# Four attention-and-MLP layers over four batches of 256 tokens

A Trainium2 kernel in raw Bass, and a series of changes to it. Each change is traced through the code, then its result is given.

Five engines run separate instruction streams, and counted semaphores order them. The sync engine loads weights, passing per-head weights through the four slots of `ring`. The Tensor engine writes products and transposes into the eight banks of `ps`, ScalarE and VectorE read them out, and Pool computes norm powers, bias rows, low-order parts and the accumulated row `vacc`. VectorE adds each result into `x` (in layer 0's attention into `x0`) and increments `rows_done`, whose counts follow the list `UPDATES`, so `rows_before(phase)` marks where a phase may begin. Layer 2's buffers `KC` and `VC` lie in `arena` and are cleared by Pool during layer 1's MLP.

## The inputs

The reference program's inputs, by name, type and shape:

~~~text
x: float32 [4, 256, 256]
ctx_2048: float32 [4, 64, 256]
mask_BxS2_ik0: int32 [4, 64]
mask_BxS2_bf1: bool [4, 64]
L0_xattn_q_w: float32 [256, 256]
L0_xattn_q_b: float32 [256]
L0_xattn_kv_w: float32 [256, 512]
L0_xattn_kv_b: float32 [512]
L0_xattn_out_w: float32 [256, 256]
L0_xattn_out_b: float32 [256]
L0_xattn_postnorm_w: float32 [256]
L0_xattn_mlp_w1: float32 [256, 1024]
L0_xattn_mlp_b1: float32 [1024]
L0_xattn_mlp_w2: float32 [1024, 256]
L0_xattn_mlp_b2: float32 [256]
L1_xattn_ln1_scale: float32 [256]
L1_xattn_ln1_offset: float32 [256]
L1_xattn_wq1: float32 [256, 2048]
L1_xattn_bq1: float32 [2048]
L1_xattn_wk1: float32 [256, 2048]
L1_xattn_bk1: float32 [2048]
L1_xattn_wv1: float32 [256, 2048]
L1_xattn_bv1: float32 [2048]
L1_xattn_wo1: float32 [2048, 256]
L1_xattn_bo1: float32 [256]
L1_xattn_bias_k1: float32 [1, 1, 16, 128]
L1_xattn_bias_v1: float32 [1, 1, 16, 128]
L1_xattn_ln2_scale: float32 [256]
L1_xattn_ln2_offset: float32 [256]
L1_xattn_wq2: float32 [256, 2048]
L1_xattn_bq2: float32 [2048]
L1_xattn_wk2: float32 [256, 2048]
L1_xattn_bk2: float32 [2048]
L1_xattn_wv2: float32 [256, 2048]
L1_xattn_bv2: float32 [2048]
L1_xattn_wo2: float32 [2048, 256]
L1_xattn_bo2: float32 [256]
L1_xattn_bias_k2: float32 [1, 1, 16, 128]
L1_xattn_bias_v2: float32 [1, 1, 16, 128]
L1_xattn_ln_mlp_scale: float32 [256]
L1_xattn_ln_mlp_offset: float32 [256]
L1_xattn_w_fc1: float32 [256, 1024]
L1_xattn_b_fc1: float32 [1024]
L1_xattn_w_fc2: float32 [1024, 256]
L1_xattn_b_fc2: float32 [256]
L2_xattn_ln1_w: float32 [256]
L2_xattn_ln1_b: float32 [256]
L2_xattn_q_w: float32 [256, 256]
L2_xattn_q_b: float32 [256]
L2_xattn_k_w: float32 [256, 256]
L2_xattn_k_b: float32 [256]
L2_xattn_v_w: float32 [256, 256]
L2_xattn_v_b: float32 [256]
L2_xattn_cproj_w: float32 [256, 256]
L2_xattn_cproj_b: float32 [256]
L2_xattn_ln2_w: float32 [256]
L2_xattn_ln2_b: float32 [256]
L2_xattn_fc_w: float32 [256, 1024]
L2_xattn_fc_b: float32 [1024]
L2_xattn_proj_w: float32 [1024, 256]
L2_xattn_proj_b: float32 [256]
L3_xattn_ln1_scale: float32 [256]
L3_xattn_ln1_offset: float32 [256]
L3_xattn_wq1: float32 [256, 2048]
L3_xattn_bq1: float32 [2048]
L3_xattn_wk1: float32 [256, 2048]
L3_xattn_bk1: float32 [2048]
L3_xattn_wv1: float32 [256, 2048]
L3_xattn_bv1: float32 [2048]
L3_xattn_wo1: float32 [2048, 256]
L3_xattn_bo1: float32 [256]
L3_xattn_bias_k1: float32 [1, 1, 16, 128]
L3_xattn_bias_v1: float32 [1, 1, 16, 128]
L3_xattn_ln2_scale: float32 [256]
L3_xattn_ln2_offset: float32 [256]
L3_xattn_wq2: float32 [256, 2048]
L3_xattn_bq2: float32 [2048]
L3_xattn_wk2: float32 [256, 2048]
L3_xattn_bk2: float32 [2048]
L3_xattn_wv2: float32 [256, 2048]
L3_xattn_bv2: float32 [2048]
L3_xattn_wo2: float32 [2048, 256]
L3_xattn_bo2: float32 [256]
L3_xattn_bias_k2: float32 [1, 1, 16, 128]
L3_xattn_bias_v2: float32 [1, 1, 16, 128]
L3_xattn_ln_mlp_scale: float32 [256]
L3_xattn_ln_mlp_offset: float32 [256]
L3_xattn_w_fc1: float32 [256, 1024]
L3_xattn_b_fc1: float32 [1024]
L3_xattn_w_fc2: float32 [1024, 256]
L3_xattn_b_fc2: float32 [256]
~~~

## The kernel

This version passes the check below. Parts that the changes do not touch are left out, as marked.

~~~python
import numpy as np
from contextlib import ExitStack
import concourse.bass as bass
from concourse import mybir
F32 = mybir.dt.float32
F32R = mybir.dt.float32r
I32 = mybir.dt.int32
U8 = mybir.dt.uint8
ACT = mybir.ActivationFunctionType
ALU = mybir.AluOpType
AX = mybir.AxisListType
P = 128
D = 256
DH = D // P
B = 4
S = 256
C = 64
TOK = B * S
TILES = TOK // P
H = 16
PAIRS = H // 2
HD = 16
HK = 128
F = 1024
FT = F // P
KEYS0 = S + C
VO = HD + 1
MASKED = -1.0e30
WIDTH = 4 * D + 1
RING = 4
WO = 3 * D + 1
VT0 = 5
ATTN = [("L1", 1), ("L1", 2), ("L3", 1), ("L3", 2)]
COLS = {}
def _col(name, n):
    COLS[name] = (sum(w for _, w in COLS.values()), n)
# ... lines 37 to 59 left out
NCOLS = sum(w for _, w in COLS.values())
ROWS = ["L0_out_b", "L0_mlp_b2", "L1_b_fc2", "L2_cproj_b", "L2_proj_b", "L3_b_fc2"]
UPDATES = [("L0", TILES), ("M0", B), ("T0", TILES), ("T1", TILES), ("M1", B),
           ("L2", TILES), ("M2", B), ("T2", TILES), ("T3", TILES), ("M3", B)]
def rows_before(phase):
    n = 0
    for name, k in UPDATES:
        if name == phase:
            return n
        n += k
    return n
# ... lines 71 to 77 left out
def build(nc, t):
    ctx = ExitStack()
    with ctx:
        def sb(name, shape, dt=F32):
            return ctx.enter_context(nc.sbuf_tensor(name, shape, dt))
        def sem(name):
            return ctx.enter_context(nc.semaphore(name))
# ... lines 85 to 98 left out
        def overlay(name, shape, dt):
            with nc.sbuf_tensor(name, shape, dt) as tile:
                return tile
        arena_r = overlay("arena_r", [P, 16384], F32R)
        arena = sb("arena", [P, 16384])
        A = arena[:, 0:8192].rearrange("p (d g r s k) -> p d g r s k", d=DH, g=2, r=PAIRS, s=4)
        VW = arena[:, 8192:16384].rearrange("p (b r n) -> p b r n", b=B, r=PAIRS)
# ... lines 106 to 114 left out
        HL = sb("HL", [P, DH, 2, KEYS0 + S], F32R)
# ... lines 116 to 119 left out
        PN = H * C + H
        prob = sb("prob", [P, 2, PN])
        wq = sb("wq", [P, 2, 2, D], F32R)
        VT = sb("VT", [P, 2, B * C])
        u = sb("u", [P, 2, D])
        vpart = sb("vpart", [P, 2, D])
        KC = arena[:, 9728:13824].rearrange("p (m b n) -> p m b n", m=4, b=B)
        VC = arena[:, 13824:14912].rearrange("p (b r e c) -> p b r e c", b=B, r=PAIRS, e=2)
# ... lines 128 to 144 left out
        KT = split_a[:, 0:4 * B * C].rearrange("p (k c n) -> p k c n", k=2, c=2)
# ... lines 146 to 169 left out
        ps = ctx.enter_context(nc.psum_tensor("ps", [P, 8, 512], F32))
# ... lines 171 to 207 left out
        k_ready = sem("k_ready")
        k_rest = sem("k_rest")
        v_ready = sem("v_ready")
        g_ready = sem("g_ready")
        u_ready = sem("u_ready")
        wq_ready = sem("wq_ready")
        vpart_ready = sem("vpart_ready")
        vacc_ready = sem("vacc_ready")
        crow_ps = sem("crow_ps")
        crow_ready = sem("crow_ready")
        a_ps = sem("a_ps")
        a_act = sem("a_act")
        vw_ps = sem("vw_ps")
        vw_act = sem("vw_act")
        vw_dve = sem("vw_dve")
        z_ready = sem("z_ready")
        zT_ps = sem("zT_ps")
        h_ready = sem("h_ready")
        s_ps = sem("s_ps")
        s_used = sem("s_used")
        s_half = sem("s_half")
        sub_half = sem("sub_half")
        e_half = sem("e_half")
        p_half = sem("p_half")
        e_ready = sem("e_ready")
        rinv_ready = sem("rinv_ready")
        p_ready = sem("p_ready")
        pT_ps = sem("pT_ps")
        pT_act = sem("pT_act")
        o_ps = sem("o_ps")
        rows_done = sem("rows_done")
        kc_step = sem("kc_step")
        kc_clear = sem("kc_clear")
        q_ps = sem("q_ps")
        q_ready = sem("q_ready")
        pv_ps = sem("pv_ps")
        on_ready = sem("on_ready")
# ... lines 245 to 248 left out
        zm_ready = sem("zm_ready")
        zmT_ps = sem("zmT_ps")
        hm_ready = sem("hm_ready")
        hH_step = sem("hH_step")
        hs_ready = sem("hs_ready")
        w_step = sem("w_step")
        w_split = sem("w_split")
        hidH_ready = sem("hidH_ready")
        hidL_ready = sem("hidL_ready")
        f1_ps = sem("f1_ps")
        hid_ready = sem("hid_ready")
        f2_ps = sem("f2_ps")
        dve_step = sem("dve_step")
        def col(name, i=0, n=1):
            at = COLS[name][0] + i
            return cols[:, at:at + n]
        PASSES = ((0, 0), (0, 1), (1, 0))
        HALF = H // 2 * C
        def up_slot(l, b, f):
            if l == 2 and b == 0:
                bank, half = ((2, 4, 5, 6)[f // 2], f % 2)
            else:
                bank, half = f // 2, f % 2
            return ps[:, bank, half * 256:(half + 1) * 256]
        TURN_M = ((7, 7), (5, 5), (4, 2), (5, 5))
        def turn_bank(l, b):
            return TURN_M[l][b] if b < 2 else 4
        JOBS = [("kc", m) for m in range(4)] + [("vc", b) for b in range(B)]
        NJ = len(JOBS)
        def step0(n):
            quad, s = n // 4, n % 4
            return quad // 4, 2 * (quad % 4) + s % 2, s // 2
        def last_step0(pair):
            return 4 * (pair // 2) + 2 + pair % 2
        def v0_out(b, j):
            bank = 4 + j if b == 0 and j < 2 else 6
            return ps[:, bank, 256:512]
        block = ctx.enter_context(nc.Block())
        SEQ = (0, 1, 3, 4)
        @block.sync
        def _(sp):
            sp.dma_start(w0, t["w0"]).then_inc(in_base, 16)
            sp.dma_start(kinT[:, :, 0, :], t["kinT"][:, :, 0, :]).then_inc(in_base, 16)
            sp.dma_start(cols[:, :], t["cols"]).then_inc(in_vec, 16)
            sp.dma_start(copies_f, t["copies"]).then_inc(in_vec, 16)
            sp.dma_start(mask_i[:, :], t["mask_i"]).then_inc(in_vec, 16)
            sp.dma_start(mask_u[:, :], t["mask_u"]).then_inc(in_vec, 16)
            sp.dma_start(bo[:, :, :], t["bo"]).then_inc(in_vec, 16)
            sp.dma_start(arena[:, 10752:11264].rearrange("p (d n) -> p d n", d=DH), t["vw0"]).then_inc(in_vw0, 16)
            sp.dma_start(kinT[:, :, 1:B, :], t["kinT"][:, :, 1:B, :]).then_inc(in_kin, 16)
            sp.dma_start(ctxT[:, :, :, :], t["ctxT"]).then_inc(in_w0, 16)
            sp.dma_start(ow0, t["ow0"]).then_inc(in_w0, 16)
            sp.dma_start(x[:, :, :], t["x"]).then_inc(in_w0, 16)
            sp.dma_start(brow[:, :, :], t["brow"]).then_inc(in_w0, 16)
            def load_mlp(l):
                if l > 0:
                    sp.wait_ge(rows_done, rows_before(f"M{l - 1}") + B)
                sp.dma_start(w1[:, :, :], t["w1"][l]).then_inc(in_w1, 16)
                sp.dma_start(w2[:, :, :], t["w2"][l]).then_inc(in_w2, 16)
            def load_keys(a):
                if a >= 2:
                    sp.wait_ge(wq_ready, (a - 1) * H)
                sp.dma_start(lnb[:, a % 2, :, 0:D], t["lnb"][a]).then_inc(in_ln, 16)
                for h in range(H):
                    n = a * H + h
                    if n >= RING:
                        sp.wait_ge(vw_ps, n - RING + 1)
                        sp.wait_ge(vpart_ready, n - RING + 1)
                    sp.dma_start(ring[:, n % RING, :], t["heads"][a, h]).then_inc(in_ring[n % RING], 16)
            load_mlp(0)
            load_keys(0)
            load_mlp(1)
            load_keys(1)
            sp.wait_ge(vw_ps, 2 * H)
            sp.wait_ge(vpart_ready, 2 * H)
            sp.dma_start(wp2, t["wp2"]).then_inc(in_l2, 16)
            sp.dma_start(vw2, t["vw2"]).then_inc(in_l2, 16)
            sp.wait_ge(rows_done, rows_before("M1"))
            sp.dma_start(ctxD, t["ctxD"]).then_inc(in_l2, 16)
            load_mlp(2)
            sp.wait_ge(rows_done, rows_before("M2"))
            load_keys(2)
            load_mlp(3)
            load_keys(3)
            for b in range(B):
                sp.wait_ge(rows_done, rows_before("M3") + b + 1)
                sp.dma_start(t["out"][b], x[:, 2 * b:2 * b + 2, :]).then_inc(stored, 16)
            sp.wait_ge(stored, 16 * B)
        @block.gpsimd
        def _(pool):
            g = nc.gpsimd
            g.memset(ident[:, :], 0.0).then_inc(pool_set, 1)
            g.memset(ones[:, :], 1.0).then_inc(pool_set, 1)
            g.memset(e16q[:, :], 0.0).then_inc(pool_set, 1)
            g.memset(e48_f[:, :], 0.0).then_inc(pool_set, 1)
            g.memset(V0, 0.0).then_inc(pool_set, 1)
            pool.wait_ge(pool_set, 5)
            g.affine_select(out=ident[:, :], in_=ident[:, :], compare_op=ALU.not_equal, fill=1.0,
                            base=0, pattern=[[-1, P]], channel_multiplier=1).then_inc(pool_set, 1)
            g.memset(e16q[:, :].rearrange("p (q r) -> p q r", q=4)[:, :, HD:HD + 1], 1.0).then_inc(pool_set, 1)
            g.memset(e48_f[0:1, :].rearrange("p (q r) -> p q r", q=2)[:, :, 48:49], 1.0).then_inc(pool_set, 1)
            g.memset(lnb[:, :, 1, D:D + 1], 1.0).then_inc(pool_set, 1)
            pool.wait_ge(pool_set, 9)
            g.memset(neg_half[:, :], -0.5).then_inc(consts_ready, 1)
            pool.wait_ge(consts_ready, 1)
            def add_row(dst, n, name):
                g.tensor_tensor(dst[:, n, :], x[:, n, :], brow[:, ROWS.index(name), :], ALU.add).then_inc(xb_ready, 1)
            pool.wait_ge(in_vec, 80)
            def keys(a, heads):
                scale, shift = lnb[:, a % 2, 0, 0:D], lnb[:, a % 2, 1, 0:D]
                for h in heads:
                    n = a * H + h
                    k = n % 2
                    if h == 0:
                        pool.wait_ge(in_ln, 16 * (a + 1))
                        g.tensor_tensor(shift, shift, scale, ALU.subtract).then_inc(g_ready, 1)
                    pool.wait_ge(in_ring[n % RING], 16 * (n // RING + 1))
                    if n >= 2:
                        pool.wait_ge(wq_ready, n - 1)
                    g.tensor_tensor(u[:, k, :], ring[:, n % RING, 512:768], scale, ALU.mult).then_inc(u_ready, 1)
                    pool.wait_ge(vpart_ready, n + 1)
                    if h == 0:
                        if a > 0:
                            pool.wait_ge(crow_ps, a)
                        g.tensor_copy(vacc[:, :], vpart[:, k, :]).then_inc(vacc_ready, 1)
                    else:
                        pool.wait_ge(vacc_ready, n)
                        g.tensor_tensor(vacc[:, :], vacc[:, :], vpart[:, k, :], ALU.add).then_inc(vacc_ready, 1)
            def split_weights(l, j):
                c, high = j // 2, j % 2 == 0
# ... lines 379 to 383 left out
                if j == 0:
                    pool.wait_ge(in_w1, 16 * (l + 1))
                if j == 8:
                    pool.wait_ge(in_w2, 16 * (l + 1))
                if high:
                    g.tensor_copy(wH, w).then_inc(w_step, 1)
                else:
                    pool.wait_ge(w_step, 8 * l + c + 1)
                    g.tensor_tensor(wL, w, wH.bitcast(F32), ALU.subtract).then_inc(w_split, 1)
            def power(phase, i, width):
                n, k = norms_before(phase) + i, i % 2
                pool.wait_ge(var_ready, n + 1)
                g.tensor_tensor(rstd[:, k, 0:width], var[:, k, 0:width], neg_half[:, 0:width], ALU.pow)\
                    .then_inc(rstd_ready, 1)
            pool.wait_ge(in_w0, 16 * 4)
            for n in range(TILES * PAIRS):
                pool.wait_ge(rinv0_ready, n + 1)
                w = prob0[:, n % 4, :].rearrange("p (e c) -> p e c", e=2)
                g.tensor_tensor(w, w, rinv[:, n % 2, 0:2].unsqueeze(2).broadcast_to([P, 2, KEYS0]), ALU.mult)\
# ... lines 403 to 409 left out
            def first_norms(a):
                power(f"T{a}", 0, 1)
                power(f"T{a}", 1, 1)
            def tokens(a):
                for n in range(TILES):
# ... lines 415 to 417 left out
                    if n == 0:
                        pool.wait_ge(crow_ready, a + 1)
                    pool.wait_ge(z_ready, SEQ[a] * TILES + n + 1)
                    g.tensor_tensor(x[:, n, :], x[:, n, :], crow[:, :], ALU.add).then_inc(xb_ready, 1)
                    pool.wait_ge(rinv_ready, 8 * a + n + 1)
                    pm = prob[:, k, 0:HALF].rearrange("p (h c) -> p h c", c=C)
                    g.tensor_tensor(pm, pm, rinv[:, k, 0:H // 2].unsqueeze(2).broadcast_to([P, H // 2, C]), ALU.mult)\
# ... lines 425 to 430 left out
            def mlp_rows(l, name):
                for b in range(B):
                    if b + 2 < B:
                        power(f"M{l}", b + 2, 2)
                    for n in (2 * b, 2 * b + 1):
                        if l > 0:
                            pool.wait_ge(zm_ready, l * B + b + 1)
                        add_row(x, n, name)
                    for pair in range(FT // 2):
                        two = slice(2 * pair, 2 * pair + 2)
                        pool.wait_ge(hidH_ready, (l * B + b) * FT // 2 + pair + 1)
                        g.tensor_tensor(hidL[:, (b + 1) % 2, two, :], hid[:, (b + 1) % 2, two, :], hidH[:, b % 2, two, :].bitcast(F32),
                                        ALU.subtract).then_inc(hidL_ready, 1)
                    if l == 1 and b == 1:
                        pool.wait_ge(rows_done, rows_before("M1"))
                        g.memset(arena[:, 9728:14912], 0.0).then_inc(kc_step, 1)
                        pool.wait_ge(kc_step, 1)
                        g.memset(VC[0:C, :, :, 0, HD:VO], 1.0).then_inc(kc_clear, 1)
                        pool.wait_ge(kc_clear, 1)
                        g.memset(VC[C:P, :, :, 1, HD:VO], 1.0).then_inc(kc_clear, 1)
                        pool.wait_ge(kc_clear, 2)
            pool.wait_ge(xb_ready, TILES)
            mlp_rows(0, "L0_mlp_b2")
            keys(0, range(2))
            first_norms(0)
            keys(0, range(2, H))
            tokens(0)
            keys(1, range(2))
            first_norms(1)
            keys(1, range(2, H))
            tokens(1)
            mlp_rows(1, "L1_b_fc2")
            power("L2", 0, 1)
            power("L2", 1, 1)
            for n in range(TILES):
                if n + 2 < TILES:
                    power("L2", n + 2, 1)
                pool.wait_ge(z_ready, 2 * TILES + n + 1)
                add_row(x, n, "L2_cproj_b")
                if n >= 4:
# ... lines 471 to 485 left out
        def _(pe):
# ... lines 487 to 501 left out
            def turn_m(l, b):
                n, k = l * B + b, b % 2
                pe.wait_ge(zm_ready, n + 1)
                if b >= 1:
                    pe.wait_ge(hm_ready, n)
                for d in range(DH):
                    for u in range(2):
                        at = d * 256 + u * P
                        last = nc.tensor.transpose(ps[:, turn_bank(l, b), at:at + P],
                                                   z[:, k, u, d * P:(d + 1) * P], ident[:, :])
                last.then_inc(zmT_ps, 1)
            def up(l, b, fs):
                n, k = l * B + b, b % 2
                if fs[0] == 0:
                    pe.wait_ge(hs_ready, n + 1)
                    if b == 0:
                        pe.wait_ge(w_split, 8 * l + 4)
                for f in fs:
                    if b >= 1 and f % 2 == 0:
                        pe.wait_ge(hid_ready, (n - 1) * FT + f + 2)
                    block = slice(f * P, (f + 1) * P)
                    o = up_slot(l, b, f)
                    for d in range(DH):
                        mm(o, w1H[:, d, block], hH[:, k, d, :], start=(d == 0), stop=False)
                        mm(o, w1H[:, d, block], hL[:, k, d, :], start=False, stop=False)
                        last = mm(o, w1L[:, d, block], hH[:, k, d, :], start=False, stop=(d == 1))
                    last.then_inc(f1_ps, 1)
                    if f == FT // 2 - 1 and 1 <= b < B - 1:
                        turn_m(l, b + 1)
            def down(l, b):
# ... lines 532 to 534 left out
                else:
                    pe.wait_ge(rows_done, rows_before(f"M{l}") + b)
                for u in range(2):
                    at = slice(u * P, (u + 1) * P)
# ... lines 539 to 546 left out
            def attend0():
                N = TILES * PAIRS
# ... lines 549 to 603 left out
                def values(n):
# ... lines 605 to 613 left out
                    last.then_inc(pv0_ps, 1)
                def output(g):
                    if g == 0:
                        pe.wait_ge(in_w0, 16 * 4)
                    pe.wait_ge(o0_ready, 2 * (g // 2 + 1))
                    bank = 7 if g == TILES - 1 else 6
                    for d in range(DH):
                        last = mm(ps[:, bank, 256:512], oT0[:, g // 2 % 2, g % 2, d, :], ow0[:, d, :],
                                  start=(d == 0), stop=(d == 1))
                    last.then_inc(o_ps, 1)
# ... lines 624 to 633 left out
                for i in range(N + 4):
# ... lines 635 to 642 left out
                    if i >= 5 and i % 2 == 1:
                        if step == 1 and b < B:
                            pe.wait_ge(v0_ready, 3 * b + 3)
                        elif step in (5, 7) and b >= 1:
                            pe.wait_ge(rows_done, 2 * (b - 1) + (1 if step == 5 else 2))
                        elif step in (9, 13) and b + 1 < B:
                            pe.wait_ge(hl_ready, 4 * (b + 1) + (2 if step == 9 else 4))
# ... lines 650 to 666 left out
                        base(3)
                    elif step in (4, 6) and 1 <= b < B:
                        output(2 * (b - 1) + (0 if step == 4 else 1))
                    elif step in (8, 12) and b + 1 < B:
                        if step == 12:
                            pe.wait_ge(o0_ready, 2 * b + 1)
                        base(4 * (b + 1) + (1 if step == 8 else 3))
                    elif step in (10, 14) and b + 1 < B:
                        values_of(b + 1, 0 if step == 10 else 1)
                    if i == N - 1:
                        turn_m(0, 0)
                    elif i == N:
                        pe.wait_ge(p0_ready, N - 1)
                        up(0, 0, range(0, 4))
                    elif i == N + 1:
                        pe.wait_ge(p0_ready, N)
                        turn_m(0, 1)
                        up(0, 0, range(4, FT))
                output(TILES - 2)
                pe.wait_ge(hm_ready, 2)
                output(TILES - 1)
            def heads_kv(a, h):
                n = a * H + h
                k, w = n % 2, ring[:, n % RING, :]
                pe.wait_ge(in_ring[n % RING], 16 * (n // RING + 1))
                if h >= 2:
                    pe.wait_ge(k_rest, n - 1)
                    pe.wait_ge(v_ready, n - 1)
                for d in range(DH):
                    mm(ps[:, k, 0:B * C], w[:, d * P:(d + 1) * P], ctxT[:, 0, d, :], start=(d == 0), stop=(d == 1))
                for d in range(DH):
                    last = mm(ps[:, k, 256:512], w[:, 256 + d * P:256 + (d + 1) * P], ctxT[:, h % 2, d, :],
                              start=(d == 0), stop=(d == 1))
                last.then_inc(kv_ps, 1)
            def turn_z(tile, n, bank=7):
                k = tile % 2
                pe.wait_ge(z_ready, n + 1)
                if n >= 1:
                    pe.wait_ge(h_ready, n)
# ... lines 706 to 708 left out
            def keys(a, seq):
                l, i = ATTN[a]
                def products(h):
                    n = a * H + h
                    k = n % 2
                    pe.wait_ge(k_rest, n + 1)
                    pe.wait_ge(wq_ready, n + 1)
                    if n >= 2:
                        pe.wait_ge(a_act, n - 1)
                    for d in range(DH):
                        for p, (c, e) in enumerate(PASSES):
                            last = mm(ps[:, 2 + k, d * B * C:(d + 1) * B * C], wq[:, k, c, d * P:(d + 1) * P], KT[:, k, e, :],
                                      start=(p == 0), stop=(p == 2))
                    last.then_inc(a_ps, 1)
                    pe.wait_ge(v_ready, n + 1)
                    if h == 0:
                        pe.wait_ge(rows_done, rows_before(f"T{a}"))
                    if n >= 2:
                        pe.wait_ge(vw_act, n - 1)
                        pe.wait_ge(vw_dve, n - 1)
                    for g in range(2):
                        last = mm(ps[:, 4 + k, g * D:(g + 1) * D], VT[:, k, g * P:(g + 1) * P],
                                  ring[:, n % RING, WO:WO + D], start=True, stop=True)
                    last.then_inc(vw_ps, 1)
                for h in range(H):
                    if h >= 1 and h + 1 < H:
                        heads_kv(a, h + 1)
                    products(h)
                    if h == 0:
                        turn_z(0, seq * TILES, bank=6)
            def tokens(a, seq):
                base = seq * TILES
                pe.wait_ge(a_act, H * (a + 1))
                def constant_row():
                    pe.wait_ge(vacc_ready, H * (a + 1))
                    pe.wait_ge(vw_act, H * (a + 1))
                    pe.wait_ge(vw_dve, H * (a + 1))
                    mm(ps[:, 6, 0:D], ones[:, :], vacc[:, :], start=True, stop=False)
                    mm(ps[:, 6, 0:D], ones[0:1, :], bo[:, a, :], start=False, stop=True).then_inc(crow_ps, 1)
                def scores(g):
                    n, k, b = base + g, g % 2, g // 2
# ... lines 750 to 753 left out
                    for half in range(2):
                        cols_of = slice(4 * half, 4 * half + 4)
                        for d in range(DH):
                            last = mm(ps[:, half, :], hT[:, k, d, 0:P],
                                      A[:, d, b // 2, cols_of, sl, :].rearrange("p r s k -> p r (s k)"),
                                      start=(d == 0), stop=(d == 1))
                        last.then_inc(s_half if half == 0 else s_ps, 1)
                def turn_p(g):
                    n, k = base + g, g % 2
# ... lines 763 to 769 left out
                    last.then_inc(pT_ps, 1)
                def output(g):
                    n, k, b = base + g, g % 2, g // 2
                    pe.wait_ge(pT_act, n + 1)
                    if g == 0:
                        pe.wait_ge(crow_ready, a + 1)
                    else:
                        pe.wait_ge(rows_done, rows_before(f"T{a}") + g)
                    for c in range(PAIRS):
                        last = mm(ps[:, 6, 0:D], pT[:, k, c, :], VW[:, b, c, :], start=(c == 0), stop=(c == PAIRS - 1))
                    last.then_inc(o_ps, 1)
# ... lines 781 to 807 left out
            def attend2(seq):
                base = seq * TILES
                pe.wait_ge(rows_done, rows_before("L2"))
                pe.wait_ge(in_l2, 48)
                project()
# ... lines 813 to 837 left out
                def values(g):
# ... lines 839 to 844 left out
                    last.then_inc(pv_ps, 1)
                def output(g):
                    pe.wait_ge(oT_ready, g + 1)
                    for d in range(DH):
                        last = mm(ps[:, 3, 256:512], oT[:, g % 2, d, :], vw2[:, 1, d, :], start=(d == 0), stop=(d == 1))
                    last.then_inc(o_ps, 1)
# ... lines 851 to 870 left out
                for i in range(TILES + 3):
                    if 1 <= i <= TILES:
                        pe.wait_ge(s_used, base + i)
                    if i >= 3:
                        pe.wait_ge(on_ready, i - 2)
                    if i >= 4:
                        pe.wait_ge(rows_done, rows_before("L2") + i - 3)
                    if 2 <= i < TILES + 2:
                        values(i - 2)
                    if i >= 3:
                        output(i - 3)
                    if i < TILES:
                        scores(i)
                    if 1 <= i <= TILES:
                        turn_p(i - 1)
                    if i + 1 < TILES:
                        queries(i + 1)
                    if i == TILES - 1:
                        turn_m(2, 0)
                    elif i == TILES + 1:
                        pe.wait_ge(hid_ready, 2 * B * FT + 2)
                        turn_m(2, 1)
                        up(2, 0, range(4, FT))
                    if i < TILES + 2:
                        turns(i + 2, i - 2)
                    if i == TILES:
                        up(2, 0, range(0, 4))
            def mlp(l):
                base = l * B
                for i in range(1, B + 1):
                    if i == 1 and l == 2:
                        up(l, i, range(0, 6))
                        pe.wait_ge(rows_done, rows_before(f"M{l}"))
                        up(l, i, range(6, FT))
                    elif i < B:
                        up(l, i, range(FT))
                    elif l % 2 == 0:
                        pe.wait_ge(hid_ready, (base + B - 1) * FT + 4)
                        heads_kv(l, 0)
                        heads_kv(l, 1)
                    if i == 1:
                        pe.wait_ge(rows_done, rows_before(f"M{l}"))
                    down(l, i - 1)
            pe.wait_ge(in_base, 32)
            attend0()
            mlp(0)
            keys(0, 0)
            tokens(0, 0)
            keys(1, 1)
            tokens(1, 1)
            mlp(1)
            attend2(2)
            mlp(2)
# ... lines 924 to 942 left out
        def _(act):
            a_ = nc.scalar.activation
            def copy(out, in_, bias):
                if bias is None:
                    return a_(out, in_, ACT.Copy)
                return a_(out, in_, ACT.Identity, bias=bias)
            act.wait_ge(in_vec, 80)
            def base0(t):
                m, w = t // 2 % 2, t % 2
# ... lines 952 to 978 left out
            def exp0(n):
# ... lines 980 to 987 left out
                last.then_inc(p0_ready, 1)
            def values0(half):
                b, d = half // 2, half % 2
                act.wait_ge(pv0_ps, 4 * (half + 1))
                if b >= 2 and d == 0:
                    act.wait_ge(o_ps, 2 * (b - 1))
                a_(oT0[:, b % 2, :, d, :], ps[:, 6, 0:2 * P].rearrange("p (u n) -> p u n", u=2), ACT.Identity,
                   bias=col("L0_v_b", d)).then_inc(o0_ready, 1)
            def turned_o(n, bias, at):
                k = n % 2
                act.wait_ge(oT_ps, n + 1)
                for d in range(DH):
                    last = a_(oT[:, k, d, :], ps[:, 7, at + d * P:at + (d + 1) * P], ACT.Identity, bias=col(bias, d))
                last.then_inc(oT_ready, 1)
            MLP = (("L0_postnorm_w", "zero", "L0_mlp_b1", ACT.Gelu_apprx_tanh),
# ... lines 1003 to 1014 left out
            def gelus(l, b, fs):
                n = l * B + b
                _, _, bias, gelu = MLP[l]
                for f in fs:
                    if f % 2 == 0:
                        act.wait_ge(f1_ps, n * FT + f + 2)
                    a_(hid[:, (b + 1) % 2, f, :], up_slot(l, b, f), gelu, bias=col(bias, f)).then_inc(hid_ready, 1)
                    if f == FT // 2 - 1 and 1 <= b < B - 1:
                        turned_m(l, b + 1)
            N = TILES * PAIRS
# ... lines 1025 to 1032 left out
            for i in range(N + 4):
# ... lines 1034 to 1060 left out
                if i >= 11 and i % 8 == 3:
                    values0(i // 8 - 1)
            def plus_one(n, bank=7):
                act.wait_ge(zT_ps, n + 1)
                a_(hT[:, n % 2, :, 0:P], ps[:, bank, 0:D].rearrange("p (d n) -> p d n", d=DH), ACT.Identity,
                   bias=ones[:, 0:1]).then_inc(h_ready, 1)
            def scaled(n, scale, offset, bank=7):
                k = n % 2
                act.wait_ge(zT_ps, n + 1)
# ... lines 1070 to 1073 left out
            def mlp(l):
                for b in range(1, B):
                    if b >= 2:
                        act.wait_ge(f2_ps, l * B + b - 1)
                    gelus(l, b, range(FT))
            def keys(a, seq):
                l, i = ATTN[a]
                if a == 0:
                    act.wait_ge(kvd_ready, 1)
                for step in range(H + 1):
                    n = a * H + step
                    k = n % 2
                    if step < H:
                        act.wait_ge(kv_ps, n + 1)
                        if n >= 2:
                            act.wait_ge(a_ps, n - 1)
                        a_(KT[:, k, 0, :], ps[:, k, 0:B * C], ACT.Identity, bias=kvd[:, 0, n:n + 1]).then_inc(k_ready, 1)
                        if n >= 2:
                            act.wait_ge(vw_ps, n - 1)
                        a_(VT[:, k, :], ps[:, k, 256:512], ACT.Identity, bias=kvd[:, 1, n:n + 1]).then_inc(v_ready, 1)
                        if n >= 2:
                            act.wait_ge(vacc_ready, n - 1)
                        a_(vpart[:, k, :], ring[:, n % RING, WO:WO + D], ACT.Copy, scale=col(f"{l}_bias_v{i}", step))\
                            .then_inc(vpart_ready, 1)
                    if step >= 1:
                        n, h = n - 1, step - 1
                        k = n % 2
                        act.wait_ge(a_ps, n + 1)
                        slots = slice(0, 4, 3) if h % 2 == 0 else slice(1, 3)
                        a_(A[:, :, :, h // 2, slots, :].rearrange("p d g s k -> p (d g) s k"),
                           ps[:, 2 + k, :].rearrange("p (dg s k) -> p dg s k", dg=4, s=2), ACT.Copy).then_inc(a_act, 1)
                        act.wait_ge(vw_ps, n + 1)
                        a_(VW[C:P, 1 - h % 2:B:2, h // 2, :], ps[C:P, 4 + k, :].rearrange("p (g n) -> p g n", g=2),
                           ACT.Copy).then_inc(vw_act, 1)
                    if step == 1:
                        plus_one(seq * TILES, bank=6)
# ... lines 1110 to 1139 left out
            def attend2(seq):
                base = seq * TILES
                act.wait_ge(kc_clear, 2)
                for n in range(0, NJ, 2):
                    act.wait_ge(proj_ps, n + 1)
# ... lines 1145 to 1186 left out
        def _(dve):
            v = nc.vector
            steps = [0]
            def link(ins):
                steps[0] += 1
                ins.then_inc(dve_step, 1)
                dve.wait_ge(dve_step, steps[0])
            def copy(out, in_, bias):
                if bias is None:
                    return v.tensor_copy(out, in_)
                return v.tensor_scalar(out, in_, bias, None, ALU.add)
            dve.wait_ge(in_vec, 80)
            for j in range(4):
                last = v.tensor_scalar(copies[:, j, :, :, :], copies_f, col("strip", j), None, ALU.mult)
# ... lines 1201 to 1234 left out
            def invert0(n):
                k = n % 2
                dve.wait_ge(p0_ready, n + 1)
                if n >= 2:
                    dve.wait_ge(w0_pool, n - 1)
                v.reciprocal(rinv[:, k, 0:2], sm[:, k, 0:2]).then_inc(rinv0_ready, 1)
            def rows0(g):
                dve.wait_ge(o_ps, g + 1)
                dve.wait_ge(xb_ready, g + 1)
                bank = 7 if g == TILES - 1 else 6
                v.tensor_tensor(x0[:, g, :], ps[:, bank, 256:512], x0[:, g, :], ALU.add).then_inc(rows_done, 1)
            def spread(src, k, u, rms):
                if rms:
# ... lines 1248 to 1252 left out
            def normalise(dst, src, k, u, rms):
                if rms:
                    return v.tensor_scalar(dst, src, rstd[:, k, u:u + 1], None, ALU.mult)
                return v.tensor_scalar(dst, src, mv[:, k, u, 0:1], rstd[:, k, u:u + 1], ALU.subtract, ALU.mult)
            def mlp_spread(l, b):
                src, rms = (x0, True) if l == 0 else (x, False)
                for u in range(2):
                    last = spread(src[:, 2 * b + u, :], b % 2, u, rms)
                last.then_inc(var_ready, 1)
# ... lines 1262 to 1272 left out
            def mlp_split(l, b):
                dve.wait_ge(hm_ready, l * B + b + 1)
                v.tensor_tensor(hL[:, b % 2, :, :], hT[:, b % 2, :, :], hH[:, b % 2, :, :].bitcast(F32), ALU.subtract)\
                    .then_inc(hs_ready, 1)
            def hidden_high(l, b, pair):
                dve.wait_ge(hid_ready, (l * B + b) * FT + 2 * pair + 2)
                two = slice(2 * pair, 2 * pair + 2)
                v.tensor_copy(hidH[:, b % 2, two, :], hid[:, (b + 1) % 2, two, :]).then_inc(hidH_ready, 1)
            N = TILES * PAIRS
            for i in range(N + 3):
# ... lines 1283 to 1297 left out
                if i == 50:
                    dve.wait_ge(rows_done, 2)
                    mlp_spread(0, 0)
                elif i == 52:
                    dve.wait_ge(rows_done, 4)
                    mlp_spread(0, 1)
                elif i in (56, 58):
# ... lines 1305 to 1309 left out
            def weights(a, h):
                l, i = ATTN[a]
                n = a * H + h
                k = n % 2
                dve.wait_ge(in_ring[n % RING], 16 * (n // RING + 1))
                if h == 0:
                    dve.wait_ge(g_ready, a + 1)
# ... lines 1317 to 1324 left out
            def keys_rest(a, h):
                n = a * H + h
                dve.wait_ge(v_ready, n + 1)
                v.scalar_tensor_tensor(KT[:, n % 2, 1, :], ps[:, n % 2, 0:B * C], kvd[:, 0, n:n + 1],
                                       KT[:, n % 2, 0, :].bitcast(F32), ALU.add, ALU.subtract).then_inc(k_rest, 1)
            def mlp(l):
                base = l * B
                def add(b):
                    dve.wait_ge(f2_ps, base + b + 1)
                    dve.wait_ge(xb_ready, TILES * XB_AT[f"M{l}"] + 2 * b + 2)
                    v.tensor_tensor(x[:, 2 * b:2 * b + 2, :], ps[:, 5:7, 0:D], x[:, 2 * b:2 * b + 2, :], ALU.add)\
                        .then_inc(rows_done, 1)
                mlp_split(l, 1)
                for b in range(B):
                    if b == 0:
                        dve.wait_ge(rows_done, rows_before(f"M{l}"))
                    if b + 2 < B:
                        mlp_spread(l, b + 2)
                        mlp_z(l, b + 2)
                    if b >= 1:
                        hidden_high(l, b, 0)
                        hidden_high(l, b, 1)
                        if b + 1 < B:
                            mlp_split(l, b + 1)
                        hidden_high(l, b, 2)
                        hidden_high(l, b, 3)
                        add(b - 1)
                if l == 1:
                    dve.wait_ge(zmT_ps, base + B)
                    dve.wait_ge(rows_done, rows_before("M1") + B // 2 + 1)
                    first_z2()
                if l % 2 == 0:
                    weights(l, 0)
                    keys_rest(l, 0)
                add(B - 1)
# ... lines 1360 to 1365 left out
            def keys(a, seq):
                dve.wait_ge(rows_done, rows_before(f"T{a}"))
                tile_spread(0)
                tile_spread(1)
                tile_z(f"T{a}", seq * TILES, 0)
                for h in range(H):
                    n = a * H + h
                    k, par = n % 2, h % 2
                    if h + 1 < H:
                        weights(a, h + 1)
                        keys_rest(a, h + 1)
                    dve.wait_ge(vw_ps, n + 1)
                    v.tensor_copy(VW[0:C, par:B:2, h // 2, :], ps[0:C, 4 + k, :].rearrange("p (g n) -> p g n", g=2))\
                        .then_inc(vw_dve, 1)
            def tile_spread(g):
                spread(x[:, g, :], g % 2, 0, False).then_inc(var_ready, 1)
# ... lines 1382 to 1387 left out
            def tokens(a, seq):
                base = seq * TILES
                def softmax(g):
# ... lines 1391 to 1394 left out
                    part = [slice(0, H // 2), slice(H // 2, H)]
                    def of(stats, half):
                        return stats[:, k, part[half]].unsqueeze(2).broadcast_to([P, H // 2, C])
                    for half in range(2):
# ... lines 1399 to 1404 left out
                        v.tensor_tensor(pm[half], main[half], of(mx2, half), ALU.subtract)\
                            .then_inc(sub_half if half == 0 else s_used, 1)
                    if a % 2 == 1 and g == TILES - 1:
                        mlp_split(a, 0)
# ... lines 1409 to 1419 left out
                def add(g):
                    dve.wait_ge(o_ps, TILES + base + g + 1)
                    dve.wait_ge(xb_ready, TILES * XB_AT[f"T{a}"] + g + 1)
                    v.tensor_tensor(x[:, g, :], ps[:, 6, 0:D], x[:, g, :], ALU.add).then_inc(rows_done, 1)
                for g in range(TILES):
                    if g + 2 < TILES:
# ... lines 1426 to 1428 left out
                    if a % 2 == 1 and g == TILES - 3:
                        dve.wait_ge(rows_done, rows_before(f"T{a}") + 2)
                        mlp_spread(a, 0)
                    elif a % 2 == 1 and g == TILES - 2:
                        mlp_z(a, 0)
                        dve.wait_ge(rows_done, rows_before(f"T{a}") + 4)
                        mlp_spread(a, 1)
                    elif a % 2 == 1 and g == TILES - 1:
# ... lines 1437 to 1452 left out
            def attend2(seq):
                base = seq * TILES
                dve.wait_ge(rows_done, rows_before("L2"))
                dve.wait_ge(kc_clear, 2)
                for n in range(1, NJ, 2):
                    dve.wait_ge(proj_ps, n + 1)
                    job_out(dve, copy, n).then_inc(proj_dve, 1)
                def queries(g):
                    dve.wait_ge(q_ps, g + 1)
                    v.tensor_tensor(qT2[:, g % 2, :, :], ps[:, 4, :].rearrange("p (m n) -> p m n", m=4),
                                    col("L2_q_b", 0, 4).unsqueeze(2).broadcast_to([P, 4, P]), ALU.add)\
                        .then_inc(q_ready, 1)
# ... lines 1465 to 1474 left out
                for i in range(TILES + 3):
# ... lines 1476 to 1489 left out
                    if i >= 3:
                        g = i - 3
                        dve.wait_ge(o_ps, TILES + base + g + 1)
                        dve.wait_ge(xb_ready, TILES * XB_AT["L2"] + g + 1)
                        v.tensor_tensor(x[:, g, :], ps[:, 3, 256:512], x[:, g, :], ALU.add).then_inc(rows_done, 1)
                    if i + 1 < TILES:
                        queries(i + 1)
# ... lines 1497 to 1514 left out
            XB_AT = {"M0": 1, "T0": 2, "T1": 3, "M1": 4, "L2": 5, "M2": 6, "T2": 7, "T3": 8, "M3": 9}
# ... lines 1516 to 1532 left out
def _halves(w):
    return np.ascontiguousarray(np.asarray(w).reshape(-1, P, w.shape[-1]).transpose(1, 0, 2))
def _padded(w):
    out = np.zeros((w.shape[0], H, 32), w.dtype)
    out[:, :, :HD] = w.reshape(w.shape[0], H, HD)
    return out.reshape(w.shape[0], H * 32)
# ... lines 1539 to 1546 left out
def _padded_bias(v, row16):
    out = np.zeros((H, 32), v.dtype)
    out[:, :HD] = v.reshape(H, HD)
    out[:, HD] = row16
    return out.reshape(4, P).T
# ... lines 1552 to 1611 left out
def kernel(**inputs):
# ... lines 1613 to 1616 left out
    for name, a in _layout(inputs).items():
        a = np.ascontiguousarray(a)
        arrays[f"in_{name}_dram"] = a
        t[name] = nc.dram_tensor(f"in_{name}_dram", a.shape, mybir.dt.from_np(a.dtype), kind="ExternalInput").ap()
# ... lines 1621 to 1623 left out
    out = nc.dram_tensor("out_0_dram", (B, S, D), F32, kind="ExternalOutput").ap()
# ... lines 1625 to 1629 left out
~~~

## The check

Each version is built for the chip and then run in the instruction-level simulator with its race detector on. The run must end, and the outputs must be finite and agree with the reference within bounds. A version can fail by a data race (a PSUM bank conflict among them), a semaphore race, a deadlock, NaN or inf, wrong values, a read of memory that it has not written, or a refusal by the build. The simulator fills memory that was never written with NaN and refuses most reads of bytes that still belong to an earlier tile.

## Change 1, to the kernel above

~~~diff
--- before.py
+++ after.py
@@ -266,11 +266,11 @@
         HALF = H // 2 * C
         def up_slot(l, b, f):
             if l == 2 and b == 0:
-                bank, half = ((2, 4, 5, 6)[f // 2], f % 2)
+                bank, half = ((0, 0), (1, 0), (2, 0), (2, 1), (3, 0), (4, 0), (4, 1), (7, 0))[f]
             else:
                 bank, half = f // 2, f % 2
             return ps[:, bank, half * 256:(half + 1) * 256]
-        TURN_M = ((7, 7), (5, 5), (4, 2), (5, 5))
+        TURN_M = ((7, 7), (5, 5), (4, 5), (5, 5))
         def turn_bank(l, b):
             return TURN_M[l][b] if b < 2 else 4
         JOBS = [("kc", m) for m in range(4)] + [("vc", b) for b in range(B)]
@@ -446,7 +446,7 @@
                         g.memset(arena[:, 9728:14912], 0.0).then_inc(kc_step, 1)
                         pool.wait_ge(kc_step, 1)
                         g.memset(VC[0:C, :, :, 0, HD:VO], 1.0).then_inc(kc_clear, 1)
-                        pool.wait_ge(kc_clear, 1)
+                        pool.wait_ge(kc_clear, 2)
                         g.memset(VC[C:P, :, :, 1, HD:VO], 1.0).then_inc(kc_clear, 1)
                         pool.wait_ge(kc_clear, 2)
             pool.wait_ge(xb_ready, TILES)
@@ -682,9 +682,9 @@
                         pe.wait_ge(p0_ready, N)
                         turn_m(0, 1)
                         up(0, 0, range(4, FT))
-                output(TILES - 2)
                 pe.wait_ge(hm_ready, 2)
-                output(TILES - 1)
+                for g in (TILES - 2, TILES - 1):
+                    output(g)
             def heads_kv(a, h):
                 n = a * H + h
                 k, w = n % 2, ring[:, n % RING, :]
@@ -888,7 +888,6 @@
                     if i == TILES - 1:
                         turn_m(2, 0)
                     elif i == TILES + 1:
-                        pe.wait_ge(hid_ready, 2 * B * FT + 2)
                         turn_m(2, 1)
                         up(2, 0, range(4, FT))
                     if i < TILES + 2:
@@ -898,11 +897,7 @@
             def mlp(l):
                 base = l * B
                 for i in range(1, B + 1):
-                    if i == 1 and l == 2:
-                        up(l, i, range(0, 6))
-                        pe.wait_ge(rows_done, rows_before(f"M{l}"))
-                        up(l, i, range(6, FT))
-                    elif i < B:
+                    if i < B:
                         up(l, i, range(FT))
                     elif l % 2 == 0:
                         pe.wait_ge(hid_ready, (base + B - 1) * FT + 4)
~~~

The change moves layer 2's first up-projection outputs and second transpose to other PSUM banks, raises a `kc_clear` wait from 1 to 2, and drops or reorders waits on `hid_ready`, `rows_done` and `hm_ready`. Two things are to be checked: whether each bank in `up_slot` and `TURN_M` is free when written, and whether increments issued before the raised `kc_clear` wait can satisfy it.

In the Tensor engine's stream `turn_m(2, 0)`, `turn_m(2, 1)` and both `up(2, 0, ...)` calls stand in `attend2`, behind `pe.wait_ge(rows_done, rows_before("L2"))`. That count is 8 + 4 + 8 + 8 + 4 = 32. Every write to a moved slot, such as f = 4 in bank 3 beside `ps[:, 3, 256:512]`, therefore needs all four updates of "M1" first.

Pool reaches the clearing code in `mlp_rows(1, "L1_b_fc2")` at `b == 1`, with `kc_clear` at 0. The memset of `VC[0:C, :, :, 0, HD:VO]` makes it 1. The second increment belongs to the memset of `VC[C:P, :, :, 1, HD:VO]`, which Pool issues after the raised wait. Pool waits for its own later instruction.

Batches 2 and 3 get no bias rows and no low-order parts from Pool: `hidL_ready` stays at 16 + 8 = 24 and `xb_ready` at 32 + 4 = 36. VectorE's `add(2)` asks for `f2_ps` 7 and `xb_ready` 38, so `rows_done` cannot pass 28 + 2 = 30. `attend2` and `load_mlp(2)` wait for 32: layer 2 never writes its moved slots, and the machine deadlocks.

Verdict: it deadlocks.

Result: the version deadlocked.

~~~text
DeadlockException: Deadlock detected!
simulate(): machine quiescent with 41 timeline(s) still parked — deadlock:
  core 0 I-11205: parked on SemWait { wait: SyncWait { sync_type: semaphore, id: 192, ant_name: Some("f2_ps"), wait_mode: sem_ge_imm, wait_value: Some(7), wait_reg: None }, receive_overhead_ns: 11 }
  core 0 I-167: parked on SemWait { wait: SyncWait { sync_type: semaphore, id: 170, ant_name: Some("rows_done"), wait_mode: sem_ge_imm, wait_value: Some(32), wait_reg: None }, receive_overhead_ns: 0 }
  core 0 I-4839: parked on DeviceAcquire { device: Engine { engine: PE, component: WAIT_STAGE }, role: OTHER, parts: DeviceParts { mask: 65535, mode: 0 } }
[cut]
~~~

## Change 2, to the kernel above

~~~diff
--- before.py
+++ after.py
@@ -898,11 +898,7 @@
             def mlp(l):
                 base = l * B
                 for i in range(1, B + 1):
-                    if i == 1 and l == 2:
-                        up(l, i, range(0, 6))
-                        pe.wait_ge(rows_done, rows_before(f"M{l}"))
-                        up(l, i, range(6, FT))
-                    elif i < B:
+                    if i < B:
                         up(l, i, range(FT))
                     elif l % 2 == 0:
                         pe.wait_ge(hid_ready, (base + B - 1) * FT + 4)
~~~

The change removes the split of layer 2's second up-projection in `mlp`, so its eight blocks run without a `rows_done` wait after the sixth. Two things are to be checked: whether the last read of `ps[:, 3, 256:512]` in `attend2` is ordered before `up(2, 1, ...)` writes bank 3, and whether the `rows_done` wait that remains before `down` orders every access `down` relies on.

In `attend2`, `output(g)` writes `ps[:, 3, 256:512]`, and VectorE's add for g = 7 is its last reader, raising `rows_done` to 40. `up(2, 1, range(FT))` puts f = 6 and 7 in bank 3. Because `fs[0] == 0`, it first runs `pe.wait_ge(hs_ready, n + 1)` with n = 9, so it needs 10. With one increment per layer and batch, the tenth is `mlp_split(2, 1)`, the first line of VectorE's `mlp` for layer 2, which follows `attend2` in the order of `UPDATES`. VectorE's queue is strict FIFO, as the Trainium skill's PSUM page states, so that increment comes after the add for g = 7. The bank is free.

`down(2, 0)` still stands behind `pe.wait_ge(rows_done, rows_before(f"M{l}"))`, which is 40. Its result is read from `ps[:, 5:7, 0:D]`. Banks 5 and 6 earlier held f = 4 to 7 of `up(2, 0, ...)`. At f = 6, `up(2, 1, ...)` waits for `hid_ready` 64 + 8 = 72, so all eight gelus are done with their slots. Output 7 is issued before `mlp(2)`, so no wait closes a circle.

Verdict: it passes the check.

Result: the version passed the check.

## Change 3, to the kernel above

~~~diff
--- before.py
+++ after.py
@@ -223,6 +223,7 @@
         z_ready = sem("z_ready")
         zT_ps = sem("zT_ps")
         h_ready = sem("h_ready")
+        hq_ready = sem("hq_ready")
         s_ps = sem("s_ps")
         s_used = sem("s_used")
         s_half = sem("s_half")
@@ -264,6 +265,12 @@
             return cols[:, at:at + n]
         PASSES = ((0, 0), (0, 1), (1, 0))
         HALF = H // 2 * C
+        def weight_part(l, c):
+            part = slice(c % 2 * 512, c % 2 * 512 + 512)
+            two = slice(2 * (c - 4), 2 * (c - 4) + 2)
+            if c < 4:
+                return w1[:, c // 2, part], w1H[:, c // 2, part], w1L[:, c // 2, part]
+            return w2[:, two, :], w2H[:, two, :], w2L[:, two, :]
         def up_slot(l, b, f):
             if l == 2 and b == 0:
                 bank, half = ((2, 4, 5, 6)[f // 2], f % 2)
@@ -293,7 +300,7 @@
             sp.dma_start(copies_f, t["copies"]).then_inc(in_vec, 16)
             sp.dma_start(mask_i[:, :], t["mask_i"]).then_inc(in_vec, 16)
             sp.dma_start(mask_u[:, :], t["mask_u"]).then_inc(in_vec, 16)
-            sp.dma_start(bo[:, :, :], t["bo"]).then_inc(in_vec, 16)
+            sp.dma_start(bo[:, :], t["bo"]).then_inc(in_vec, 16)
             sp.dma_start(arena[:, 10752:11264].rearrange("p (d n) -> p d n", d=DH), t["vw0"]).then_inc(in_vw0, 16)
             sp.dma_start(kinT[:, :, 1:B, :], t["kinT"][:, :, 1:B, :]).then_inc(in_kin, 16)
             sp.dma_start(ctxT[:, :, :, :], t["ctxT"]).then_inc(in_w0, 16)
@@ -313,14 +320,14 @@
                     n = a * H + h
                     if n >= RING:
                         sp.wait_ge(vw_ps, n - RING + 1)
-                        sp.wait_ge(vpart_ready, n - RING + 1)
+                        sp.wait_ge(vacc_ready, n - RING + 1)
                     sp.dma_start(ring[:, n % RING, :], t["heads"][a, h]).then_inc(in_ring[n % RING], 16)
             load_mlp(0)
             load_keys(0)
             load_mlp(1)
             load_keys(1)
             sp.wait_ge(vw_ps, 2 * H)
-            sp.wait_ge(vpart_ready, 2 * H)
+            sp.wait_ge(vacc_ready, 2 * H)
             sp.dma_start(wp2, t["wp2"]).then_inc(in_l2, 16)
             sp.dma_start(vw2, t["vw2"]).then_inc(in_l2, 16)
             sp.wait_ge(rows_done, rows_before("M1"))
@@ -355,6 +362,7 @@
                 g.tensor_tensor(dst[:, n, :], x[:, n, :], brow[:, ROWS.index(name), :], ALU.add).then_inc(xb_ready, 1)
             pool.wait_ge(in_vec, 80)
             def keys(a, heads):
+                l, i = ATTN[a]
                 scale, shift = lnb[:, a % 2, 0, 0:D], lnb[:, a % 2, 1, 0:D]
                 for h in heads:
                     n = a * H + h
~~~

The change makes the sync engine wait on `vacc_ready` instead of `vpart_ready` before reusing `ring`, indexes `bo` with two subscripts in its load, and adds `hq_ready`, `weight_part` and an unpacking of `ATTN[a]`. Two things are to be checked: whether `vacc_ready` covers every `ring` read that `vpart_ready` covered without a circular wait, and whether `bo[:, :]` matches `t["bo"]` and the later `bo[:, a, :]`.

ScalarE reads `ring` into `vpart` and increments `vpart_ready`. For head n Pool runs `pool.wait_ge(vpart_ready, n + 1)` and then one `vacc` instruction, so `vacc_ready` also rises by one per head. Before loading head n, sync asks for n - 3, which is Pool's `vacc` instruction for head n - 4, the slot's previous head. That instruction waited for ScalarE's read of the same head, so the old coverage is kept. The `vw_ps` wait is unchanged.

Pool's path to `vacc` for head m asks for that head's own `in_ring`, `wq_ready` m - 1 and `vpart_ready` m + 1. At the first head of an attention it also asks for `in_ln`, which sync issues ahead of that attention's heads, and when `a > 0` for `crow_ps` a, which comes from the previous attention's sixteen heads. None needs head m + 4, so no circle forms. The wait for `2 * H` = 32 names head 31, loaded earlier.

`bo[:, a, :]` shows three dimensions. A missing trailing subscript takes the whole dimension, as in `t["heads"][a, h]`, so `bo[:, :]` covers what `bo[:, :, :]` did, and `in_vec` still reaches 80. `hq_ready`, `weight_part` and the two unpacked names add no instruction.

Verdict: it passes the check.

Result: the version passed the check.
